# A change to a kernel

A Trainium2 kernel in raw Bass. Each change is traced through the code before it is run; then its result is given, and at the end why.

## The inputs

From the reference program:

~~~python
kernel_name = 'mk_xattn_ffn_d1_seqx_r4_8e2e26'
~~~

The reference program's inputs, by name, type and shape:

~~~text
x: float32 [4, 512, 256]
ctx_768: float32 [4, 512, 192]
L0_xattn_Wq: float32 [256, 256]
L0_xattn_bq: float32 [256]
L0_xattn_Wk: float32 [192, 256]
L0_xattn_bk: float32 [256]
L0_xattn_Wv: float32 [192, 256]
L0_xattn_bv: float32 [256]
L0_ffn_Wr: float32 [8, 256]
L0_ffn_W1: float32 [8, 1024, 256]
L0_ffn_b1: float32 [8, 1024]
L0_ffn_W2: float32 [8, 256, 1024]
L0_ffn_b2: float32 [8, 256]
~~~

## The kernel

This version passes the check below. Parts that the changes do not touch are left out, as marked.

~~~python
import math
from contextlib import ExitStack
import concourse.bass as bass
from concourse import mybir
F32 = mybir.dt.float32
F16 = mybir.dt.float16
BF16 = mybir.dt.bfloat16
I32 = mybir.dt.int32
ALU = mybir.AluOpType
ACT = mybir.ActivationFunctionType
AX = mybir.AxisListType
P = 128
B, LQ, D = 4, 512, 256
LK, TXT = 512, 192
E, M = 8, 1024
EPS = 1e-5
LEAST = -3e38
SCALE = float(D) ** -0.5
QT = LQ // P
KT = LK // P
NT = B * QT
DC = D // P
MC = M // P
TXT2 = TXT - P
FEAT = TXT + 1
PART = [P, FEAT - P]
N = NT * P
META = 4
ROW = D + META
TR = 2 * P
REGION = TR + N
UNITS = 2 * E
RING = 4
STAGE = list(range(RING + 1)) + [(u - RING - 1) % RING for u in range(RING + 1, UNITS)]
XBUF = 3
WARM2 = 5
WARM3 = 6
MQ = MC // 4
FIRST_E = E - 1
MINI = -(-((B - 2) * LQ - FIRST_E * (P - 1)) // P)
EARLY = -(-(2 * (B - 1) * LQ - MINI * P - E * (TR - 1)) // TR)
BLOCKS = (2 * N - MINI * P - EARLY * TR + E * (P - 1)) // P
SINGLES = E - 1
PAIRS = (BLOCKS - SINGLES) // 2
LATE = PAIRS + SINGLES
SLOTS = EARLY + LATE + MINI
# ... lines 47 to 53 stand in the diff
    singles = list(range(EARLY + PAIRS, EARLY + LATE))
    alone = EARLY + PAIRS - SINGLES - 1
    first = list(range(EARLY + LATE, SLOTS))
    return first + pairs[:alone] + [s for both in zip(pairs[alone:-1], singles) for s in both] + pairs[-1:]
TILES = expert_tiles()
NTILES = len(TILES)
LAST = NTILES - 1
def is_pair(t):
    return TILES[t] < EARLY + PAIRS
def halves(t):
    return 2 if is_pair(t) else 1
def width(t):
    return P * halves(t)
def chunks(t):
    return MQ * 2 // halves(t)
def groups(t):
    return MC // chunks(t)
BEFORE = [sum(halves(k) for k in range(t)) for t in range(NTILES + 1)]
GROUPS = [sum(groups(k) for k in range(t)) for t in range(NTILES + 1)]
def projection_order():
    def steps(name, b, count):
        return [(name, b, k) for k in range(count)]
    order = steps("a", 0, DC) + steps("qb", 0, 1)
    b = 0
    order += steps("v", 0, KT)[0:1] + steps("xt", 0, 2) + steps("v", 0, KT)[1:3] + steps("q", 0, 2)
    order += steps("v", 0, KT)[3:4] + steps("sum", 0, 1) + steps("xt", b + 1, 2) + steps("q", b + 1, 2)
    order += steps("sum", 1, 1) + steps("v", b + 1, KT)[0:2] + steps("v", b + 1, KT)[2:4]
    for b in range(1, B - 1):
        order += steps("x2t", b - 1, 2) + steps("sum", 2 * b, 1) + steps("logits", b - 1, 1) + steps("xt", b + 1, 2)
        order += steps("q", b + 1, 2) + steps("rank", b - 1, 1) + steps("sum", 2 * b + 1, 1) + steps("v", b + 1, KT)[0:2]
        order += steps("v", b + 1, KT)[2:4]
    b = B - 1
    order += steps("x2t", b - 1, 2) + steps("sum", 2 * b, 1) + steps("logits", b - 1, 1) + steps("rank", b - 1, 1)
    order += steps("sum", 2 * b + 1, 1) + steps("x2t", b, 2) + steps("logits", b, 1) + steps("rank", b, 1)
    return {use: n for n, use in enumerate(order)}
def taken_by_vector(use):
    return use[0] in ("rank", "sum", "qb") or use[0:2] == ("v", 0)
def build(nc, x, ctxT, WqT, bq, WkT, WvB, WrT, W1T, b1, W2T, b2, rows, out):
    uses = projection_order()
    with ExitStack() as ctx:
        def psum(name, shape, dt=F32):
            return ctx.enter_context(nc.psum_tensor(name, shape, dt))
        def sem(name):
            return ctx.enter_context(nc.semaphore(name))
# ... lines 98 to 104 left out
        before = sb("before", [P, P], BF16)
# ... lines 106 to 132 left out
        nextrow = sb("nextrow", [P, B + 1, E])
# ... lines 134 to 154 left out
        send = [sb(f"send{k}", [P, QT, ROW]) for k in range(2)]
# ... lines 156 to 168 left out
        place = sb("place", [P, B, 2, QT], I32)
        xm = sb("xm", [P, MB, 2, META])
# ... lines 171 to 212 left out
        o_ps = [psum(f"o_ps{i}", [P, 512]) for i in range(2)]
        h_ps = [s_ps[0], s_ps[1], t_ps[0], t_ps[1]]
        y_ps = o_ps
        wqk_in = sem("wqk_in")
        wv_in = sem("wv_in")
        ones_row = sem("ones_row")
        wr_in = sem("wr_in")
        b_in = sem("b_in")
        x_in = [sem(f"x_in{i}") for i in range(XBUF)]
        ctx_in = [sem(f"ctx_in{i}") for i in range(2)]
        b2_in = sem("b2_in")
        prep = sem("prep")
        busy_set = sem("busy_set")
        consts = sem("consts")
        qb_ready = sem("qb_ready")
        b1q_ready = sem("b1q_ready")
        proj_full = sem("proj_full")
        proj_free = [sem(f"proj_free{i}") for i in range(2)]
        stats1_ready = sem("stats1_ready")
        stats2_ready = sem("stats2_ready")
        ln_var = sem("ln_var")
        ln_rstd = sem("ln_rstd")
        xn_ready = sem("xn_ready")
        ln2_var = sem("ln2_var")
        ln2_rstd = sem("ln2_rstd")
        xn2_ready = sem("xn2_ready")
        s_full = sem("s_full")
        max_ready = sem("max_ready")
        p_ready = sem("p_ready")
        t_full = sem("t_full")
        pt_ready = sem("pt_ready")
        inv_ready = sem("inv_ready")
        o_full = sem("o_full")
        x2_ready = sem("x2_ready")
        gap_ready = sem("gap_ready")
        ratio_ready = sem("ratio_ready")
        row_split = sem("row_split")
# ... lines 250 to 256 stand in the diff
        down_ready = sem("down_ready")
        high_ready = sem("high_ready")
        low_ready = sem("low_ready")
        chain = sem("chain")
        tables_ready = sem("tables_ready")
        spare_set = sem("spare_set")
        stored = sem("stored")
        added = sem("added")
        xt_in = [sem(f"xt_in{i}") for i in range(XB)]
        meta_in = [sem(f"meta_in{i}") for i in range(MB)]
        h_full = sem("h_full")
        g_ready = sem("g_ready")
        gs_ready = sem("gs_ready")
        y_full = sem("y_full")
        y_ready = sem("y_ready")
        g_high = sem("g_high")
        y_biased = sem("y_biased")
        gated = sem("gated")
        warmed = sem("warmed")
        def bank_of(*use):
            return proj[uses[use] % 2]
        def unit_tiles(u):
            e = u // 2
            return (w1h[:, e, :], w1l[:, e, :]) if u % 2 == 0 else (w2h[:, e, :], w2l[:, e, :])
        def rows_in(t):
            return 16 * (t // XB + 1)
        def metas_in(t):
            return 16 * (t // MB + 1)
        def split_of(t, m):
            return GROUPS[t] + m // chunks(t) + 1
        block = ctx.enter_context(nc.Block())
        @block.sync
        def _(sp):
            def load_unit(u):
                earlier = [k for k in range(u) if STAGE[k] == STAGE[u]]
                if earlier:
                    sp.wait_ge(low_ready, earlier[-1] + 1)
                src = W1T[u // 2] if u % 2 == 0 else W2T[u // 2]
                c = DC if u % 2 == 0 else MC
                sp.dma_start(stages[STAGE[u]].rearrange("p (c n) -> p c n", c=c),
                             src.rearrange("(c p) n -> p c n", p=P)).then_inc(staged_in[STAGE[u]], 16)
            def load_ctx(b):
                if b >= 2:
                    sp.wait_ge(s_full, QT * (b - 1))
                sp.dma_start(ctx_sb[b % 2][:, 0, :], ctxT[b, 0:P, :]).then_inc(ctx_in[b % 2], 16)
                sp.dma_start(ctx_sb[b % 2][0:TXT2, 1, :], ctxT[b, P:TXT, :]).then_inc(ctx_in[b % 2], 16)
            def load_x(b):
                if b >= XBUF:
                    sp.wait_ge(xn2_ready, b - XBUF + 1)
                    sp.wait_ge(stored, 16 * (b - XBUF + 1))
                sp.dma_start(x_sb[b % XBUF], x[b].rearrange("(t p) d -> p t d", p=P)).then_inc(x_in[b % XBUF], 16)
            load_x(0)
            sp.dma_start(wqT_sb[:, :, 0:D], WqT.rearrange("(c p) n -> p c n", p=P)).then_inc(wqk_in, 16)
            sp.dma_start(wkT_sb[:, :, 0:FEAT], WkT.rearrange("(c p) n -> p c n", p=P)).then_inc(wqk_in, 16)
            load_ctx(0)
            sp.dma_start(wv_sb[:, 0, :], WvB[0:P, :]).then_inc(wv_in, 16)
            sp.dma_start(wv_sb[0:FEAT - P, 1, :], WvB[P:FEAT, :]).then_inc(wv_in, 16)
            load_unit(0)
            load_unit(1)
            load_x(1)
            sp.dma_start(wr_sb[:], WrT.rearrange("(c p) n -> p c n", p=P)).then_inc(wr_in, 16)
            load_unit(2)
            load_unit(3)
            load_ctx(1)
            load_unit(4)
            sp.wait_ge(proj_full, uses["qb", 0, 0] + 1)
            load_x(2)
            for u in range(5, UNITS):
                load_unit(u)
                if u == 6:
                    load_ctx(2)
                if u == 8:
                    load_x(3)
                if u == 10:
                    load_ctx(3)
            def load_rows(t):
                if t >= XB:
                    sp.wait_ge(h_full, GROUPS[t - XB + 1])
                if t >= MB:
                    sp.wait_ge(added, 16 * BEFORE[t - MB + 1])
                slot, wide = TILES[t], width(t)
                first = sp.value_load(row_of[0:1, slot:slot + 1], min_val=0, max_val=E * REGION - wide)
                sp.dma_start_transpose(xT[:, t % XB, :, 0:wide],
                                       rows[bass.ds(first, wide), 0:D].bitcast(F16)).then_inc(xt_in[t % XB], 16)
                sp.dma_start(xm[:, t % MB, 0:halves(t), :],
# ... lines 342 to 361 stand in the diff
            sp.wait_ge(stored, 16 * B)
            sp.wait_ge(added, 16 * BEFORE[NTILES])
        @block.gpsimd
        def _(pool):
            nc.gpsimd.memset(busy[:], 1.0).then_inc(busy_set, 1)
            nc.gpsimd.memset(ident[:], 0.0).then_inc(prep, 1)
            nc.gpsimd.memset(ones[:], 1.0).then_inc(prep, 1)
            nc.gpsimd.memset(send[0][:], 0.0).then_inc(prep, 1)
            nc.gpsimd.memset(ones32[:], 1.0)
            nc.gpsimd.memset(half[:], -0.5)
            nc.gpsimd.memset(euler[:], math.e)
            nc.gpsimd.memset(none[:], 0.0)
            nc.gpsimd.memset(again[:], 0.0)
            nc.gpsimd.memset(sq[:], 0.0)
            nc.gpsimd.memset(warm[:], 0.0)
            nc.gpsimd.memset(slot_min[:, PAIRS:LATE], float(PAIRS))
            nc.gpsimd.memset(slot_wide[:, 0:PAIRS], float(TR))
            nc.gpsimd.memset(slot_wide[:, PAIRS:LATE], float(P))
            exact = dict(allow_small_or_imprecise_dtypes=True)
            nc.gpsimd.iota(spare[:], pattern=[[P, 2]], base=N, channel_multiplier=1).then_inc(prep, 1)
            pool.wait_ge(prep, 4)
            nc.gpsimd.tensor_copy(send[0][:, 0:2, ROW - 1:ROW].bitcast(I32),
                                  spare[:].unsqueeze(2)).then_inc(prep, 1)
            nc.gpsimd.affine_select(out=ident[:], in_=ident[:], compare_op=ALU.not_equal, fill=1.0, base=0,
                                    pattern=[[-1, P]], channel_multiplier=1)
            nc.gpsimd.affine_select(out=before[:], in_=ones[:], compare_op=ALU.is_gt, fill=0.0, base=0,
                                    pattern=[[1, P]], channel_multiplier=-1)
            nc.gpsimd.iota(rank8[:], pattern=[[0, QT], [-1, E]], base=E, channel_multiplier=0, **exact)
            nc.gpsimd.iota(token[:], pattern=[[P, NT]], base=0, channel_multiplier=1)
            nc.gpsimd.iota(slot_no[:], pattern=[[1, EARLY]], base=0, channel_multiplier=0, **exact)
            nc.gpsimd.iota(slot_row[:], pattern=[[TR, EARLY]], base=0, channel_multiplier=0, **exact)
            nc.gpsimd.iota(slot_min[:, 0:PAIRS], pattern=[[1, PAIRS]], base=0, channel_multiplier=0, **exact)
            nc.gpsimd.iota(slot_add[:], pattern=[[1, LATE]], base=0, channel_multiplier=0, **exact)
            nc.gpsimd.iota(expert_no[:], pattern=[[1, E]], base=0, channel_multiplier=0, **exact)
            nc.gpsimd.iota(seg_no[:], pattern=[[1, SEG]], base=0, channel_multiplier=0, **exact)
            nc.gpsimd.iota(lane[:], pattern=[[P, 2]], base=0, channel_multiplier=1, **exact)
            nc.gpsimd.iota(base[:], pattern=[[REGION, E]], base=TR, channel_multiplier=0, **exact).then_inc(consts, 1)
            pool.wait_ge(consts, 1)
            def rsqrt(which, b, var, done):
                pool.wait_ge(var, b + 1)
                nc.gpsimd.tensor_tensor(rstd[:, which, b * QT:(b + 1) * QT], vare[:, which, b * QT:(b + 1) * QT],
                                        half[:, b * QT:(b + 1) * QT], ALU.pow).then_inc(done, 1)
# ... lines 404 to 415 stand in the diff
                if not last:
                    rsqrt(0, b + 1, ln_var, ln_rstd)
                if not b:
                    pool.wait_ge(prep, 5)
                    for e in range(E):
                        pool.dma_start(rows[e * REGION:e * REGION + TR, :].rearrange("(h p) d -> p h d", p=P),
                                       send[0][:, 0:2, :]).then_inc(pads_set, 16)
                    pool.dma_start(out[N:N + TR, :].rearrange("(h p) d -> p h d", p=P),
# ... lines 424 to 435 stand in the diff
                    if r == 0:
                        pool.wait_ge(added, 16 * (BEFORE[t] + r))
                    pool.indirect_dma_start(out=out, out_offset=bass.IndirectOffsetOnAxis(
                                                ap=xm[:, t % MB, r, META - 1:META].bitcast(I32), axis=0),
                                            in_=y2[:, t % 2, r, :], in_offset=None, compute_op=ALU.add).then_inc(added, 16)
            second_over_first(B - 1)
# ... lines 442 to 450 stand in the diff
                scatter(t)
        @block.tensor
        def _(pe):
            pe.wait_ge(busy_set, 1)
            for k in range(WARM):
                nc.tensor.matmul(o_ps[0][:], busy[:, 0:P], busy[:], start=True, stop=True)
            def begin(use):
                n = uses[use]
                if n >= 2:
                    pe.wait_ge(proj_free[n % 2], n // 2)
                return proj[n % 2]
            def taken(use):
                pe.wait_ge(proj_free[uses[use] % 2], uses[use] // 2 + 1)
            def fold():
                pe.wait_ge(wqk_in, 32)
                for c in range(DC):
                    bank = begin(("a", 0, c))
                    for k in range(DC):
                        i = nc.tensor.matmul(bank[:, 0:FEAT], wqT_sb[:, k, c * P:(c + 1) * P], wkT_sb[:, k, 0:FEAT],
                                             start=(k == 0), stop=(k == DC - 1))
                    i.then_inc(proj_full, 1)
                pe.wait_ge(b_in, 32)
                bank = begin(("qb", 0, 0))
                for c in range(2):
                    for k in range(DC):
                        i = nc.tensor.matmul(bank[0:PART[c], c:c + 1], wkT_sb[:, k, c * P:c * P + PART[c]], bq_sb[:, k:k + 1],
                                             start=(k == 0), stop=(k == DC - 1))
                i.then_inc(proj_full, 1)
            def values(b, chunks=range(KT)):
                if b == 0:
                    pe.wait_ge(wv_in, 32)
                    pe.wait_ge(ones_row, 2)
                pe.wait_ge(ctx_in[b % 2], 32 * (b // 2 + 1))
                for k in chunks:
                    bank = begin(("v", b, k))
                    for t in range(2):
                        i = nc.tensor.matmul(bank[:, 0:D], ctx_sb[b % 2][0:PART[t], t, k * P:(k + 1) * P],
# ... lines 488 to 552 left out
            def ranks(b):
                bank = begin(("rank", b, 0))
                pe.wait_ge(chosen_ready, b + 1)
                m = chosen[:].rearrange("p q e -> p (q e)")
                n = QT * E
                nc.tensor.matmul(bank[:, 0:n], before[:], m, start=True, stop=False, skip_group_check=True)
                for k in range(1, QT):
                    nc.tensor.matmul(bank[:, k * E:n], ones[:], m[:, 0:n - k * E], start=False, stop=False,
                                     skip_group_check=True)
                for k in range(QT):
                    i = nc.tensor.matmul(bank[:, n:n + E], ones[:], m[:, k * E:(k + 1) * E], start=False,
                                         stop=(k == QT - 1), skip_group_check=True)
                i.then_inc(proj_full, 1)
# ... lines 566 to 602 left out
            for b in range(1, B - 1):
# ... lines 604 to 619 left out
                ranks(b - 1)
# ... lines 621 to 655 left out
            def expert(t):
                slot = TILES[t]
                if t == 0:
                    pe.wait_ge(tables_ready, 1)
                if t == MINI:
                    pe.wait_ge(tables_ready, 2)
                return pe.value_load(expert_of[0:1, slot:slot + 1], min_val=0, max_val=E - 1)
            def firsts(t, e, s):
                if t == 0:
                    pe.wait_ge(low_ready, 2 * FIRST_E - 1)
                if t == MINI:
                    pe.wait_ge(low_ready, UNITS - 1)
                for piece in range(2 * s * chunks(t), 2 * (s + 1) * chunks(t)):
                    hidden(t, e, piece)
            def seconds(t, e, r, s):
                if t == 0:
                    pe.wait_ge(low_ready, 2 * FIRST_E)
                if t == MINI:
                    pe.wait_ge(low_ready, UNITS)
                for m in range(s * chunks(t), (s + 1) * chunks(t)):
                    second(t, e, r, m)
            b = B - 1
            scores(b, 0)
            scores(b, 1)
            turn_normal(b - 1)
            add_all(2 * b)
            scores(b, 2)
            turn_probs(b, 0)
            logits(b - 1)
            turn_probs(b, 1)
            scores(b, 3)
            attend(b, 0)
            turn_probs(b, 2)
            attend(b, 1)
            ranks(b - 1)
            add_all(2 * b + 1)
            turn_probs(b, 3)
            attend(b, 2)
            attend(b, 3)
            e0 = expert(0)
            firsts(0, e0, 0)
# ... lines 697 to 704 stand in the diff
            seconds(1, e1, 0, 1)
            e2 = expert(2)
            logits(b)
            firsts(2, e2, 0)
# ... lines 709 to 715 stand in the diff
                    pe.wait_ge(tables_ready, 3)
# ... lines 717 to 722 stand in the diff
                now = then
            then = expert(LAST)
            firsts(LAST, then, 0)
            firsts(LAST, then, 1)
            for s in range(groups(LAST - 1)):
                seconds(LAST - 1, now, 0, s)
            firsts(LAST, then, 2)
            firsts(LAST, then, 3)
            for k in range(2):
                for r in range(2):
                    seconds(LAST, then, r, 2 * k)
                    seconds(LAST, then, r, 2 * k + 1)
        @block.scalar
        def _(act):
            act.dma_start(bq_sb[:], bq).then_inc(b_in, 16)
            act.dma_start(b1_sb[:], b1).then_inc(b_in, 16)
            def take(use, out_ap, in_ap, bias=None, scale=1.0):
                n = uses[use]
                if taken_by_vector(use):
                    return
                act.wait_ge(proj_full, n + 1)
                if bias is None:
                    nc.scalar.activation(out_ap, in_ap, ACT.Copy, scale=scale).then_inc(proj_free[n % 2], 1)
                else:
                    nc.scalar.activation(out_ap, in_ap, ACT.Identity, bias=bias, scale=scale).then_inc(proj_free[n % 2], 1)
            def soft(b, q):
                n = QT * b + q
                act.wait_ge(max_ready, n + 1)
                if n >= 2:
                    act.wait_ge(t_full, n - 1)
                nc.scalar.activation(probs[:, n % 2, :], s_ps[n % 2][:, 0:LK], ACT.Exp, bias=negmax[:, n:n + 1],
                                     accum_out=rowsum[:, n:n + 1]).then_inc(p_ready, 1)
            def take_turned(b, q):
                n = QT * b + q
                act.wait_ge(t_full, n + 1)
                if n >= 2:
                    act.wait_ge(o_full, n - 1)
                nc.scalar.activation(probsT[:, n % 2, :, :].rearrange("p a b -> p (a b)"), t_ps[n % 2][:],
                                     ACT.Copy).then_inc(pt_ready, 1)
            def square(u):
                if u == UNITS - 1:
                    act.wait_ge(xn_ready, B)
                    act.wait_ge(proj_full, uses["xt", B - 1, 1] + 1)
                if u == 0:
                    act.wait_ge(consts, 1)
                act.wait_ge(staged_in[STAGE[u]], 16 * STAGE[0:u + 1].count(STAGE[u]))
                nc.scalar.activation(unit_tiles(u)[u < UNITS - 1].bitcast(BF16), stages[STAGE[u]], ACT.Square,
                                     accum_out=sq[:, u, 0:1]).then_inc(squared, 1)
            def high(u):
                if u == UNITS - 2:
                    act.wait_ge(stored, 16 * (B - 1))
                act.wait_ge(scale_ready, u // 2 + 1)
# ... lines 775 to 829 left out
            for b in range(1, B - 1):
# ... lines 831 to 859 left out
            def expert(t):
                slot = TILES[t]
                if t == 0:
                    act.wait_ge(down_ready, 1)
                    act.wait_ge(tables_ready, 1)
                if t == MINI:
                    act.wait_ge(tables_ready, 2)
# ... lines 867 to 880 left out
            b = B - 1
# ... lines 882 to 899 left out
            e1 = expert(1)
# ... lines 901 to 903 left out
            gelu(1, 0, e1)
            store(b)
            gelu(1, 1, e1)
            turned_rows("x2t", b)
            take_logits(b)
            for t in range(MINI, NTILES):
                if t == FIRST_LATE:
                    act.wait_ge(tables_ready, 3)
                e = expert(t)
                for s in range(groups(t)):
                    gelu(t, s, e)
        @block.vector
        def _(dve):
# ... lines 917 to 946 left out
                nc.vector.tensor_copy(v_sb[:, k, :], proj[n % 2][:, 0:D]).then_inc(proj_free[n % 2], 1)
            def aggregate(which, b):
                dve.wait_ge((stats1_ready, stats2_ready)[which], QT * (b + 1))
                for q in range(QT):
                    i = nc.vector.bn_aggr(mv[:, which, QT * b + q, :], stats[:, which, QT * b + q, :])
                mark("moments", i)
            def add_eps(which, b):
                after("moments")
                tiles = slice(QT * b, QT * (b + 1))
                nc.vector.tensor_scalar(vare[:, which, tiles], mv[:, which, tiles, 1], EPS, None,
                                        ALU.add).then_inc((ln_var, ln2_var)[which], 1)
            def normal(which, b, q, dst, src):
                n = QT * b + q
                return nc.vector.tensor_scalar(dst, src, mv[:, which, n, 0:1], rstd[:, which, n:n + 1],
                                               ALU.subtract, ALU.mult)
            def ln1_moment(b, q):
                if q == 0:
                    dve.wait_ge(x_in[b % XBUF], 16 * (b // XBUF + 1))
                nc.vector.bn_stats(stats[:, 0, QT * b + q, :], x_sb[b % XBUF][:, q, :]).then_inc(stats1_ready, 1)
            def ln1_apply(b, q):
                if q == 0:
                    dve.wait_ge(ln_rstd, b + 1)
                    if b:
                        dve.wait_ge(proj_full, uses["xt", b - 1, 1] + 1)
                i = normal(0, b, q, xn[:, q, :], x_sb[b % XBUF][:, q, :])
                if q == QT - 1:
                    i.then_inc(xn_ready, 1)
            def ln2_apply(b):
                dve.wait_ge(ln2_rstd, b + 1)
                if b:
                    dve.wait_ge(proj_full, uses["x2t", b - 1, 1] + 1)
                    dve.wait_ge(row_split, 2 * b)
                for q in range(QT):
                    i = normal(1, b, q, xn2[:, q, :], x_sb[b % XBUF][:, q, :])
                i.then_inc(xn2_ready, 1)
            def halves_of(b):
                return (send[b % 2][:, :, k * (D // 2):(k + 1) * (D // 2)].bitcast(F16) for k in range(2))
# ... lines 984 to 990 stand in the diff
                high, rest = halves_of(b)
                nc.vector.tensor_copy(high, xn2[:]).then_inc(row_split, 1)
            def rows_low(b):
                dve.wait_ge(row_split, 2 * b + 1)
                high, rest = halves_of(b)
                nc.vector.tensor_tensor(rest, xn2[:], high, ALU.subtract).then_inc(row_split, 1)
            def row_max(b, q):
                n = QT * b + q
                dve.wait_ge(s_full, n + 1)
                nc.vector.tensor_reduce(negmax[:, n:n + 1], s_ps[n % 2][:, 0:LK], AX.X, ALU.max,
                                        negate=True).then_inc(max_ready, 1)
            def invert(b, q):
                n = QT * b + q
                dve.wait_ge(p_ready, n + 1)
                nc.vector.reciprocal(rowinv[:, n:n + 1], rowsum[:, n:n + 1]).then_inc(inv_ready, 1)
            def residual(b, q):
                n = QT * b + q
                dve.wait_ge(inv_ready, n + 1)
                dve.wait_ge(o_full, n + 1)
                nc.vector.scalar_tensor_tensor(out=x_sb[b % XBUF][:, q, :], in0=o_ps[n % 2][:, 0:D], scalar=rowinv[:, n:n + 1],
                                               in1=x_sb[b % XBUF][:, q, :], op0=ALU.mult, op1=ALU.add).then_inc(x2_ready, 1)
            def ln2_moment(b, q):
                n = QT * b + q
                dve.wait_ge(x2_ready, n + 1)
                nc.vector.bn_stats(stats[:, 1, n, :], x_sb[b % XBUF][:, q, :]).then_inc(stats2_ready, 1)
            def scale_bounds(e):
                n = uses["sum", e, 0]
                both = slice(2 * e, 2 * e + 2)
                sums = proj[n % 2][:, 0:2]
                dve.wait_ge(proj_full, n + 1)
                if e == 0:
                    mark("b1_sum", nc.vector.tensor_copy(b1_sum[:], proj[n % 2][:, 2:2 + UNITS]))
                nc.vector.tensor_scalar(bound[:, both, 0], sums, 2.0, 2.0 ** -100, ALU.mult, ALU.max)
                after("b1_sum")
                nc.vector.scalar_tensor_tensor(out=bound[:, both, 1], in0=sums, scalar=4.0 * D,
                                               in1=b1_sum[:, both], op0=ALU.mult, op1=ALU.add).then_inc(proj_free[n % 2], 1)
            def scale_power(e):
# ... lines 1028 to 1055 left out
            def extra(b):
                return send[b % 2][:, :, D:ROW]
# ... lines 1058 to 1116 left out
            def gate_second(b):
                after("gate_first")
                nc.vector.tensor_tensor(extra(b)[:, :, 1], ratio[:], extra(b)[:, :, 0], ALU.mult)
            def place_next(b):
                n = uses["rank", b, 0]
                bank = proj[n % 2]
                dve.wait_ge(proj_full, n + 1)
                ahead = nextrow[:, b, :].unsqueeze(1).to_broadcast([P, QT, E])
                mark("next_at", nc.vector.tensor_tensor(next_at[:], bank[:, 0:QT * E].rearrange("p (q e) -> p q e", e=E),
                                                        ahead, ALU.add))
                nc.vector.tensor_tensor(nextrow[:, b + 1, :], bank[:, QT * E:QT * E + E], nextrow[:, b, :],
                                        ALU.add).then_inc(proj_free[n % 2], 1)
            def place_picks(b):
                after("next_at")
                nc.vector.tensor_tensor(place_of[:, 0], next_at[:], first_one, ALU.mult)
                mark("place_of", nc.vector.tensor_tensor(place_of[:, 1], next_at[:], second_one, ALU.mult))
            def place_sums(b):
                after("place_of")
                nc.vector.tensor_reduce(place[:, b, :, :], place_of[:], AX.X, ALU.max).then_inc(gate_ready, 1)
# ... lines 1136 to 1144 left out
            def first_have():
                counted(B - 3)
                mark("have", nc.vector.tensor_tensor(have[:, first], nextrow[:, B - 2, first], base[:, first], ALU.subtract))
# ... lines 1148 to 1158 left out
            def first_begin():
                after("last_whole")
                nc.vector.tensor_tensor(early_hot[:, 0:MINI, first], per_slot(slot_no[:, 0:MINI], MINI, FIRST_E),
                                        per_part(last_whole[:, first], MINI, FIRST_E), ALU.is_ge)
                mark("first_whole", nc.vector.tensor_tensor(first_whole[:, first], last_whole[:, first], whole_f[:, first],
                                                            ALU.subtract))
            def first_expert():
                after("first_whole")
                nc.vector.tensor_scalar(left[:, first], first_whole[:, first], -1.0, float(MINI), ALU.mult, ALU.add)
                nc.vector.scalar_tensor_tensor(out=start_row[:, first], in0=first_whole[:, first], scalar=-float(P),
                                               in1=base[:, first], op0=ALU.mult, op1=ALU.add)
                mark("early_expert", nc.vector.tensor_reduce(early_expert[:, 0:MINI], early_hot[:, 0:MINI, first], AX.X, ALU.add))
            def first_hot():
# ... lines 1172 to 1174 left out
                nc.vector.tensor_copy(expert_of[:, first_slots], early_expert[:, 0:MINI])
                nc.vector.tensor_scalar(rank_of[:, first_slots], early_expert[:, 0:MINI], -1.0, float(E), ALU.mult, ALU.add)
                mark("early_hot", nc.vector.tensor_tensor(early_hot[:, 0:MINI, first],
                                                          per_slot(early_expert[:, 0:MINI], MINI, FIRST_E),
                                                          per_part(expert_no[:, first], MINI, FIRST_E), ALU.is_equal))
            def first_rows():
# ... lines 1181 to 1183 left out
                mark("early_row", nc.vector.tensor_tensor(early_row[:, 0:MINI, first], early_hot[:, 0:MINI, first],
                                                          per_part(start_row[:, first], MINI, FIRST_E), ALU.mult))
            def first_at_row():
                after("early_row")
                mark("early_at", nc.vector.tensor_reduce(early_at[:, 0:MINI], early_row[:, 0:MINI, first], AX.X, ALU.add))
            def first_done():
                after("early_at")
                nc.vector.scalar_tensor_tensor(out=row_of[:, first_slots], in0=slot_no[:, 0:MINI], scalar=float(P),
                                               in1=early_at[:, 0:MINI], op0=ALU.mult, op1=ALU.add).then_inc(tables_ready, 1)
            def early_have():
                counted(B - 2)
                after("early_row")
                mark("have", nc.vector.tensor_tensor(have[:], nextrow[:, B - 1, :], rest2[:], ALU.subtract))
# ... lines 1197 to 1229 left out
            def early_done():
                after("early_at")
                nc.vector.tensor_tensor(row_of[:, 0:EARLY], early_at[:], slot_row[:], ALU.add).then_inc(tables_ready, 1)
            def late_table():
                end = nextrow[:, B, :]
# ... lines 1235 to 1255 left out
            def late_rows():
                end = nextrow[:, B, :]
# ... lines 1258 to 1272 left out
                nc.vector.tensor_copy(row_of[:, EARLY:EARLY + LATE], late_start[:]).then_inc(tables_ready, 1)
# ... lines 1274 to 1326 left out
            for b in range(1, B - 1):
# ... lines 1328 to 1374 left out
                place_next(b - 1)
                scale_bounds(2 * b + 1)
                gate_second(b - 1)
                place_picks(b - 1)
                invert(b, 3)
                place_sums(b - 1)
# ... lines 1381 to 1391 left out
            def split(t, s, e):
                if t == 0:
                    dve.wait_ge(low_ready, 2 * FIRST_E)
                dve.wait_ge(g_ready, GROUPS[t] + s + 1)
                m, n = slice(s * chunks(t), (s + 1) * chunks(t)), slice(0, width(t))
                by = up[:, bass.ds(e * 2, 1), 1:2].rearrange("p a n -> p (a n)").bitcast(F32)
                nc.vector.tensor_scalar(gh[:, t % 2, m, n], g[:, m, n], by, None, ALU.mult).then_inc(g_high, 1)
                dve.wait_ge(g_high, GROUPS[t] + s + 1)
                nc.vector.scalar_tensor_tensor(out=gl[:, t % 2, m, n], in0=g[:, m, n], scalar=by, in1=gh[:, t % 2, m, n],
                                               op0=ALU.mult, op1=ALU.subtract).then_inc(gs_ready, 1)
            def gate(t):
                dve.wait_ge(meta_in[t % MB], metas_in(t))
                slot, n = TILES[t], slice(0, halves(t))
                rank = rank_of[:, slot:slot + 1]
                first, second, choice = (xm[:, t % MB, n, c] for c in range(3))
# ... lines 1407 to 1429 left out
            def expert(t):
                slot = TILES[t]
                if t == 0:
                    dve.wait_ge(tables_ready, 1)
                if t == MINI:
                    dve.wait_ge(tables_ready, 2)
                return dve.value_load(expert_of[0:1, slot:slot + 1], min_val=0, max_val=E - 1)
            b = B - 1
# ... lines 1438 to 1479 left out
            place_next(b - 1)
            gate_second(b - 1)
            place_picks(b - 1)
            scale_bounds(2 * b + 1)
            place_sums(b - 1)
# ... lines 1485 to 1501 left out
            early_hots()
            low(u + 1, 0)
            ln2_moment(b, 3)
            early_rows()
            aggregate(1, b)
            early_ats()
            e0 = expert(0)
            low(u + 1, 1)
            add_eps(1, b)
            low(u + 2, 0)
            split(0, 0, e0)
            split(0, 1, e0)
            e1 = expert(1)
            early_done()
            ln2_apply(b)
            low(u + 2, 1)
            split(1, 0, e1)
            split(1, 1, e1)
            rows_high(b)
            low(u + 3, 0)
            low(u + 3, 1)
            gate(0)
            route_top(b)
            rows_low(b)
            route_less(b)
            result(0, 0, e0)
            route_first_at(b)
            route_first8(b)
            route_first_one(b)
            route_others(b)
            route_gap(b)
            e2 = expert(2)
            route_second_at(b)
            route_second_rank(b)
            route_second8(b)
            route_second_one(b)
            split(2, 0, e2)
            route_chosen(b)
# ... lines 1540 to 1553 stand in the diff
                    result(t - 1, halves(t - 1) - 1, before)
                if t + 1 == FIRST_LATE:
                    dve.wait_ge(tables_ready, 3)
                then = expert(t + 1)
                for s in range(groups(t + 1)):
                    split(t + 1, s, then)
                gate(t)
                if is_pair(t):
                    result(t, 0, now)
                if t == MINI:
                    late_table()
                if t == MINI + 1:
                    late_rows()
                before, now = now, then
            result(LAST - 2, halves(LAST - 2) - 1, before)
            then = expert(LAST)
            split(LAST, 0, then)
            split(LAST, 1, then)
            gate(LAST - 1)
            result(LAST - 1, 0, now)
            split(LAST, 2, then)
            split(LAST, 3, then)
            gate(LAST)
            result(LAST, 0, then)
            result(LAST, 1, then)
def kernel(x, ctx_768, L0_xattn_Wq, L0_xattn_bq, L0_xattn_Wk, L0_xattn_bk, L0_xattn_Wv, L0_xattn_bv,
           L0_ffn_Wr, L0_ffn_W1, L0_ffn_b1, L0_ffn_W2, L0_ffn_b2):
    import numpy as np
    from concourse import bacc
    from concourse.bass_utils import run_bass_kernel_spmd
    def lay(a, *axes):
        a = np.asarray(a)
        return np.ascontiguousarray(a.transpose(*axes) if axes else a)
    arrays = {
        "x": lay(x),
        "ctxT": lay(ctx_768, 0, 2, 1),
        "WqT": lay(L0_xattn_Wq, 1, 0),
        "bq": lay(np.asarray(L0_xattn_bq).reshape(DC, P), 1, 0),
        "WkT": lay(np.concatenate([np.asarray(L0_xattn_Wk), np.asarray(L0_xattn_bk)[None]]), 1, 0),
        "WvB": lay(np.concatenate([np.asarray(L0_xattn_Wv), np.asarray(L0_xattn_bv)[None]])),
        "WrT": lay(L0_ffn_Wr, 1, 0),
        "W1T": lay(L0_ffn_W1, 0, 2, 1),
        "b1": lay(np.asarray(L0_ffn_b1).reshape(E, MC, P), 2, 0, 1),
        "W2T": lay(L0_ffn_W2, 0, 2, 1),
        "b2": lay(L0_ffn_b2),
    }
    nc = bacc.Bacc("TRN2", target_bir_lowering=False, num_devices=1)
    args = [nc.dram_tensor(n, a.shape, mybir.dt.from_np(a.dtype), kind="ExternalInput").ap() for n, a in arrays.items()]
    out = nc.dram_tensor("out", (N + TR, D), F32, kind="ExternalOutput").ap()
    rows = nc.dram_tensor("rows", (E * REGION, ROW), F32).ap()
    build(nc, *args, rows, out)
    r = run_bass_kernel_spmd(nc, [arrays], core_ids=[0])
    return r.results[0]["out"][:N].reshape(B, LQ, D)
~~~

## The check

Each version is built for the chip and then run in the instruction-level simulator with its race detector on. The run must end, and the outputs must be finite and agree with the reference within bounds. A version can fail by a data race, a semaphore race, a deadlock, NaN or inf, wrong values, a read of memory that it has not written, or a refusal by the build. The simulator fills memory that was never written with NaN and refuses most reads of bytes that still belong to an earlier tile.

## Change 1, to the kernel above

~~~diff
--- before.py
+++ after.py
@@ -47,7 +47,7 @@
 FIRST_LATE = MINI + EARLY
 SEG = 2 * E
 XB = 2
-MB = 4
+MB = 6
 WARM = 14
 def expert_tiles():
     pairs = list(range(EARLY + PAIRS))
@@ -250,7 +250,7 @@
         pads_set = sem("pads_set")
         chosen_ready = sem("chosen_ready")
         gate_ready = sem("gate_ready")
-        sent = [sem(f"sent{i}") for i in range(2)]
+        sent = [sem(f"sent{i}") for i in range(4)]
         staged_in = [sem(f"staged_in{i}") for i in range(RING + 1)]
         squared = sem("squared")
         scale_ready = sem("scale_ready")
@@ -342,20 +342,22 @@
                              rows[bass.ds(first, wide), D:ROW].rearrange("(h p) d -> p h d", p=P)).then_inc(meta_in[t % MB], 16)
             sp.wait_ge(tables_ready, 1)
             sp.wait_ge(pads_set, 16 * E)
-            for i in range(2):
-                sp.wait_ge(sent[i], 16 * QT * 2)
+            for i in range(4):
+                sp.wait_ge(sent[i], 16 * QT)
             sp.wait_ge(s_full, QT * B)
             load_rows(0)
             load_rows(1)
+            sp.wait_ge(tables_ready, 2)
+            for i in range(2):
+                sp.wait_ge(sent[i], 16 * QT * 2)
+            load_rows(MINI)
             sp.wait_ge(low_ready, UNITS - 1)
             sp.dma_start(b2_sb[:], b2.partition_broadcast(P)).then_inc(b2_in, 16)
-            sp.wait_ge(tables_ready, 2)
-            sp.wait_ge(sent[0], 16 * QT * 4)
-            for t in range(MINI, FIRST_LATE):
+            for t in range(MINI + 1, FIRST_LATE):
                 load_rows(t)
             sp.wait_ge(tables_ready, 3)
-            for i in range(2):
-                sp.wait_ge(sent[i], 16 * QT * 4)
+            for i in range(4):
+                sp.wait_ge(sent[i], 16 * QT * 2)
             for t in range(FIRST_LATE, NTILES):
                 load_rows(t)
             sp.wait_ge(spare_set, 16)
@@ -404,12 +406,16 @@
             def second_over_first(b):
                 pool.wait_ge(gap_ready, b + 1)
                 nc.gpsimd.tensor_tensor(ratio[:], euler[:], gap[:], ALU.pow).then_inc(ratio_ready, 1)
-            def send_rows(b, k, tiles=range(QT)):
+            def send_rows(b, k, tiles=range(QT), paced=False):
                 pool.wait_ge(gate_ready, b + 1)
                 pool.wait_ge(row_split, 2 * (b + 1))
                 for q in tiles:
+                    landing = sent[2 * (b % 2) + q % 2]
+                    ahead = (k * QT + q) // 2
+                    if paced and ahead:
+                        pool.wait_ge(landing, 16 * (QT * (b // 2) + ahead))
                     pool.indirect_dma_start(out=rows, out_offset=bass.IndirectOffsetOnAxis(ap=place[:, b, k, q:q + 1], axis=0),
-                                            in_=send[b % 2][:, q, :], in_offset=None).then_inc(sent[b % 2], 16)
+                                            in_=send[b % 2][:, q, :], in_offset=None).then_inc(landing, 16)
             rsqrt(0, 0, ln_var, ln_rstd)
             for b in range(B):
                 last = b == B - 1
@@ -424,12 +430,14 @@
                                    send[0][:, 0:2, 0:D]).then_inc(spare_set, 16)
                 if b:
                     second_over_first(b - 1)
-                    send_rows(b - 1, 0)
+                    send_rows(b - 1, 0, paced=last)
                 if not last:
                     rsqrt(1, b, ln2_var, ln2_rstd)
-                if b:
-                    send_rows(b - 1, 1)
+                    if b:
+                        send_rows(b - 1, 1)
+            send_rows(B - 2, 1, range(0, 2), paced=True)
             rsqrt(1, B - 1, ln2_var, ln2_rstd)
+            send_rows(B - 2, 1, range(2, QT), paced=True)
             def scatter(t):
                 for r in range(halves(t)):
                     pool.wait_ge(y_ready, BEFORE[t] + r + 1)
@@ -442,9 +450,13 @@
             pool.wait_ge(stored, 16 * (B - 1))
             pool.wait_ge(spare_set, 16)
             scatter(0)
-            send_rows(B - 1, 0)
-            send_rows(B - 1, 1)
-            for t in range(1, FIRST_LATE):
+            send_rows(B - 1, 0, range(0, 2), paced=True)
+            scatter(1)
+            send_rows(B - 1, 0, range(2, QT), paced=True)
+            send_rows(B - 1, 1, range(0, 2), paced=True)
+            scatter(2)
+            send_rows(B - 1, 1, range(2, QT), paced=True)
+            for t in range(3, FIRST_LATE):
                 scatter(t)
             pool.wait_ge(stored, 16 * B)
             for t in range(FIRST_LATE, NTILES):
@@ -697,8 +709,8 @@
             firsts(0, e0, 1)
             e1 = expert(1)
             firsts(1, e1, 0)
+            firsts(1, e1, 1)
             seconds(0, e0, 0, 0)
-            firsts(1, e1, 1)
             seconds(0, e0, 0, 1)
             turn_normal(b)
             seconds(1, e1, 0, 0)
@@ -709,7 +721,6 @@
             firsts(2, e2, 1)
             firsts(2, e2, 2)
             firsts(2, e2, 3)
-            ranks(b)
             now = e2
             for t in range(MINI, LAST - 1):
                 if t + 1 == FIRST_LATE:
@@ -717,6 +728,8 @@
                 then = expert(t + 1)
                 for s in range(groups(t + 1)):
                     firsts(t + 1, then, s)
+                    if t == MINI and s == 1:
+                        ranks(b)
                 for r in range(halves(t)):
                     for s in range(groups(t)):
                         seconds(t, now, r, s)
@@ -984,7 +997,8 @@
             def rows_high(b):
                 dve.wait_ge(xn2_ready, b + 1)
                 if b >= 2:
-                    dve.wait_ge(sent[b % 2], 32 * QT * (b // 2))
+                    for i in range(2):
+                        dve.wait_ge(sent[2 * (b % 2) + i], 16 * QT * (b // 2))
                 if b == 0:
                     dve.wait_ge(pads_set, 16 * E)
                     dve.wait_ge(spare_set, 16)
@@ -1540,14 +1554,14 @@
             split(2, 1, e2)
             gate_sum(b)
             split(2, 2, e2)
-            place_next(b)
             gate_first(b)
-            place_picks(b)
-            gate_second(b)
-            place_sums(b)
             gate(1)
             result(1, 0, e1)
+            gate_second(b)
             split(2, 3, e2)
+            place_next(b)
+            place_picks(b)
+            place_sums(b)
             before, now = e1, e2
             for t in range(MINI, LAST - 1):
                 if t > MINI:
~~~

### Trace

1. Hunks in order.
- `MB` 4 to 6: `xm`, `meta_in`, `metas_in`, and the `added` wait in `load_rows`.
- `sent` becomes four semaphores.
- Sync queue: new `sent` thresholds, and `load_rows(MINI)` goes ahead of the `b2` load.
- Pool: `send_rows` gets `paced` and a semaphore per parity of `q`. Batch 2's second half splits around `rsqrt(1, B - 1)`. Batch 3's sends interleave with `scatter(0..2)`.
- Tensor: `firsts(1, e1, 1)` precedes `seconds(0, e0, 0, 0)`, and `ranks(b)` goes inside the firsts of tile 3.
- Vector: `rows_high` waits on two semaphores, and `place_next/picks/sums(b)` follow `split(2, 3, e2)`.

2. Constants. MINI = ceil(135/128) = 2, EARLY = ceil(776/256) = 4, FIRST_LATE = 6. BLOCKS = 3832 // 128 = 29, PAIRS = 11, LATE = 18, NTILES = 24. Tiles 0 and 1 are single (2 groups), and tile 2 onward begins with pairs (4 groups). BEFORE = 0,1,2,4,6,8,10 and GROUPS = 0,2,4,8,12.

3. `MB`. `xm` grows by 2·2·4·4 = 64 bytes per partition, and the whole allocation is not printed. Four semaphores are added to well under a hundred; the chip has 256. Tile 6 reuses slot 0 and waits `added >= 16 * BEFORE[1]` = 16, so scatter 0 has finished reading its indices. Tile 8 waits 16·BEFORE[3] = 64, which covers tile 2. The last tile, 23, takes slot 5 and waits for tiles through 17. Could a later scatter's increments make up an earlier one's count? `pool.wait_ge(added, 16 * (BEFORE[t] + r))` at r = 0 drains everything earlier, so no. `metas_in(6)` = 32 on `meta_in[0]` matches the second load.

4. Counts on `sent`. Each batch issues 8 DMAs, 4 per parity, so 64 per semaphore. Batches 0 and 2 use `sent[0..1]`; 1 and 3 use `sent[2..3]`. Tiles 0 and 1 need batches 0 and 1: all four at 16·QT = 64. Early tiles add batch 2: `sent[0..1]` at 128. Late tiles: all four at 128. Each threshold is the full sum.

5. Can batch 2 contribute to the 64 meant for batch 0? `send_rows` waits `row_split >= 2 * (b + 1)`, hence on `rows_high(2)`, which waits both `sent[0]` and `sent[1]` at 16·4·1 = 64. Batch 3 is tied to batch 1 likewise through indices 2 and 3. The Trainium skill's DMA page warns that two DMAs in flight on one semaphore can satisfy an intermediate count early. Unpaced batches 0 and 1 are only waited for at their totals, so the warning does not bite.

6. Paced waits. For b = 2, k = 0: q = 0,1 have `ahead` 0; q = 2,3 wait 16·(4+1) = 80. For k = 1: q = 0,1 wait 96; q = 2,3 wait 112. At each wait exactly one DMA is outstanding on that semaphore. Batch 3 has the same numbers on indices 2 and 3. No intermediate value is ambiguous.

7. Are all sends kept? The loop at b = 1, 2 sends both halves of batches 0 and 1. At b = 3 it sends batch 2 half 0, and the two calls after it send tiles 0-1 and 2-3 of half 1. Batch 3 gets (0; 0,1), (0; 2,3), (1; 0,1), (1; 2,3). Scatters run 0, 1, 2, then 3..5, then 6..23. Nothing is dropped.

8. Sync queue cycle around `b2`. `result(0, 0, e0)` presumably needs `b2_in` (its body is not printed). The `b2` load now stands behind `tables_ready >= 2`, `sent[0..1] >= 128`, and `load_rows(2)` with `h_full >= 2`. `early_done()` precedes `result(0...)` on Vector. Batch 2's last sends need `gate_ready` 3 from `place_sums(b - 1)` and `rsqrt(1, 3)`, fed by `add_eps(1, b)`; both are earlier on Vector. `h_full` 2 comes from `firsts(0...)`. No edge returns to `result(0)`.

9. `firsts(1, e1, 1)` moved. It fills group 3, and `h_ps` has four banks matching groups 0..3. The body of `hidden` is not printed. The last attention readers of these banks are ordered before `attend(b, 3)`, which consumes `pt_ready` results. Rows of tile 1 come from `load_rows(1)`, which does not depend on `seconds(0)`. The move adds no wait on Vector's split of tile 1.

10. `ranks(b)` after `firsts(3, then, 1)`. Could Vector's `place_next(b)` block what Tensor needs to reach `ranks`? Tile 3's rows need `h_full >= GROUPS[2]` = 4 and, with MB = 6, no `added`. `sent[2..3]` at 128 is not asked for before tile 6. With a bank per group, groups 8 and 9 need gelu of groups 4 and 5, that is gelu(2,0) and gelu(2,1), which depend on tile 1's splits, already issued on Vector. `chosen_ready` follows `split(2, 0, e2)`, which needs only `firsts(2, e2, 0)`. `split(2, 3, e2)` needs `firsts(2, e2, 3)`, which Tensor issues before `ranks`. `result(1, 0, e1)` needs `seconds(1...)`, earlier still. The wait closes. `uses` order also holds: logits then rank, with no other `proj` use between.

11. Pool against Vector. `send_rows(B - 1, 0, range(0, 2))` waits `gate_ready` 4 before `scatter(1)`. Nothing before `place_sums(b)` on Vector needs `scatter(1)`: `result(1)` is the first use of `y2` slot 1. `scatter(2)` needs `result(2, 1)`, issued in Vector's t = 3 turn; tile 2's `y2` slot waits at most for scatter 0, and tile 3's for scatter 1. Both precede `scatter(2)` on Pool. Tile 6 rows need the sends after `scatter(2)`, and Vector first splits tile 6 at t = 5. No cycle.

12. Send contents. `gate_first` writes column 0 and `gate_second` column 1; both precede `place_sums(b)`, whose `gate_ready` releases the send. `after("gate_first")` keeps the read ordered. `late_table()` at t = 2 still follows `place_next(b)`; its body is in unprinted lines, and the distance in program order shrinks only.

13. Accumulation into `out`. Early scatters cover tokens of batches 0..2, stored under `stored >= 48`; `pool.wait_ge(stored, 16 * B)` still precedes tile 6. Rows of batch 3 being written while tiles 2..5 load are disjoint from the rows those tiles name, since the early table counts only three batches.

14. Weighing. The riskiest new arrangement is `ranks(b)` within tile 3's firsts while batch 3's sends wait on it. It is closed by the absence of any tile-3 load wait on `sent[2..3]` or `added`. The remaining doubt lies in unprinted bodies of `hidden`, `gate` and `late_table`. The forecast is a pass.

Verdict before the run: it passes the check (chance of passing: 85 in 100).

### Result

The version passed the check. It also gave the right result on a Trainium2 chip.

## Why change 1 passed

A near version failed with a semaphore race:

~~~text
SemaphoreRace: Pool (I-790) waits for semaphore $141 sent0 >= 144, which can be met by Pool (I-784) (incremented it to 144) and also by Pool (I-787) (incremented it to 160): on hardware the wait may pass after either.
~~~

From that version to this one (the hunks that bear on the fault; 2 others are left out):

~~~diff
--- before.py
+++ after.py
@@ -251,5 +251,5 @@
         chosen_ready = sem("chosen_ready")
         gate_ready = sem("gate_ready")
-        sent = [sem(f"sent{i}") for i in range(2)]
+        sent = [sem(f"sent{i}") for i in range(4)]
         staged_in = [sem(f"staged_in{i}") for i in range(RING + 1)]
         squared = sem("squared")
@@ -343,11 +343,12 @@
             sp.wait_ge(tables_ready, 1)
             sp.wait_ge(pads_set, 16 * E)
-            for i in range(2):
-                sp.wait_ge(sent[i], 16 * QT * 2)
+            for i in range(4):
+                sp.wait_ge(sent[i], 16 * QT)
             sp.wait_ge(s_full, QT * B)
             load_rows(0)
             load_rows(1)
             sp.wait_ge(tables_ready, 2)
-            sp.wait_ge(sent[0], 16 * QT * 4)
+            for i in range(2):
+                sp.wait_ge(sent[i], 16 * QT * 2)
             load_rows(MINI)
             sp.wait_ge(low_ready, UNITS - 1)
@@ -356,6 +357,6 @@
                 load_rows(t)
             sp.wait_ge(tables_ready, 3)
-            for i in range(2):
-                sp.wait_ge(sent[i], 16 * QT * 4)
+            for i in range(4):
+                sp.wait_ge(sent[i], 16 * QT * 2)
             for t in range(FIRST_LATE, NTILES):
                 load_rows(t)
@@ -410,9 +411,10 @@
                 pool.wait_ge(row_split, 2 * (b + 1))
                 for q in tiles:
-                    behind = k * QT + q - 1
-                    if paced and behind > 0:
-                        pool.wait_ge(sent[b % 2], 16 * (2 * QT * (b // 2) + behind))
+                    landing = sent[2 * (b % 2) + q % 2]
+                    ahead = (k * QT + q) // 2
+                    if paced and ahead:
+                        pool.wait_ge(landing, 16 * (QT * (b // 2) + ahead))
                     pool.indirect_dma_start(out=rows, out_offset=bass.IndirectOffsetOnAxis(ap=place[:, b, k, q:q + 1], axis=0),
-                                            in_=send[b % 2][:, q, :], in_offset=None).then_inc(sent[b % 2], 16)
+                                            in_=send[b % 2][:, q, :], in_offset=None).then_inc(landing, 16)
             rsqrt(0, 0, ln_var, ln_rstd)
             for b in range(B):
@@ -994,5 +998,6 @@
                 dve.wait_ge(xn2_ready, b + 1)
                 if b >= 2:
-                    dve.wait_ge(sent[b % 2], 32 * QT * (b // 2))
+                    for i in range(2):
+                        dve.wait_ge(sent[2 * (b % 2) + i], 16 * QT * (b // 2))
                 if b == 0:
                     dve.wait_ge(pads_set, 16 * E)
~~~

The place most easily broken is the paced wait in `send_rows`. The near version put all eight sends of a batch on one semaphore and waited at `16 * (2 * QT * (b // 2) + behind)`. For batch 2 the sends q = 0 and q = 1 go out without a wait. Before q = 2, `behind` is 1, so the wait is 16·(8+1) = 144, the value in the message. The semaphore stood at 128, and the two outstanding sends raise it to 144 and 160, so either may finish first and meet the wait.

Here `landing = sent[2 * (b % 2) + q % 2]` separates even and odd q. Before q = 2 only q = 0 is outstanding on `sent[0]`, and 16·(4+1) = 80 can come from it alone. The later waits, 96 and 112, likewise each follow one outstanding send. Unpaced batches 0 and 1 are waited for at their totals, 64 per semaphore, and `rows_high` waits for both before batch 2 or 3 can add more.

The deciding rule is the message's: a wait must not be satisfiable by an increment that it did not count, unless that increment is ordered after the wait or after the increments that it counted. The Trainium skill's DMA page gives the hardware side: two DMAs in flight on one semaphore can fill an intermediate count before the first has landed.

The trace in hindsight. The forecast was right. Step 6 decided it: "At each wait exactly one DMA is outstanding on that semaphore" holds for the waits at 80, 96 and 112, and steps 4 and 5 close the totals 64 and 128. Step 14 named `ranks(b)` as the riskiest arrangement, while the near version's run failed at the paced sends that step 6 had closed. Steps 8 to 12 lean in part on left-out bodies: `result`, `hidden`, the scalar engine's `gelu`, and `late_table`. The pass settles those for the simulator, and the right result on the chip agrees with it.

To carry over. When a change paces DMAs with intermediate waits on a shared semaphore, count the DMAs outstanding on it at each wait. If two independent ones can be in flight, a count below their total names neither.
